# A change to a kernel

A Trainium2 kernel in raw Bass. Each change is traced through the code before it is run; then its result is given, and at the end why.

## The inputs

The reference program's inputs, by name, type and shape:

~~~text
x: float32 [64, 64, 1024]
itok_B_3_7: int32 [64]
itok_B_4_50: int32 [64]
L0_cond_A: float32 [8, 1024, 16]
L0_cond_B: float32 [8, 16, 1024]
L0_ffn_W_base: float32 [1024, 1024]
L0_ffn_b_base: float32 [1024]
L0_ffn_lora_A: float32 [16, 8, 1024]
L0_ffn_lora_B: float32 [16, 1024, 8]
L0_ffn_router_W: float32 [16, 1024]
L0_ffn_router_b: float32 [16]
L0_ffn_domain_prior: float32 [16]
L0_ffn_active: int32 [4]
L1_cond_A: float32 [64, 1024, 16]
L1_cond_B: float32 [64, 16, 1024]
L1_ffn_W: float32 [1024, 1024]
L1_ffn_b: float32 [1024]
L1_ffn_A: float32 [4, 8, 1024]
L1_ffn_Bm: float32 [4, 1024, 8]
L1_ffn_Wr: float32 [4, 1024]
~~~

## The kernel

This version passes the check below. Parts that the changes do not touch are left out, as marked.

~~~python
from contextlib import ExitStack
import concourse.bass as bass
from concourse import mybir
F32 = mybir.dt.float32
F32R = mybir.dt.float32r
BF16 = mybir.dt.bfloat16
I32 = mybir.dt.int32
ALU = mybir.AluOpType
ACT = mybir.ActivationFunctionType
AX = mybir.AxisListType
P = 128
D = 1024
KT = D // P
SEQS = 64
LEN = 64
RANK = 16
GROUP = 8
STEPS = SEQS // GROUP
TOK = GROUP * LEN
HALF = TOK // 2
HSEQ = GROUP // 2
HR_ = HSEQ * RANK
ADAPT0 = 8
EXP = 4
ER = 8
LR = EXP * ER
FC = EXP * (ER + 1)
HC = P + LR + 2
CH = 4
KC = KT // CH
TT = TOK // P
SLOT = KT * RANK
PACK = KT * (2 * ER + 1) + 2
SLOTS = 2 * CH
SPARE = SLOTS - 1
WRING = 3
WIDE = D + FC
WIDE_PARTS = ((slice(0, 384), 0), (slice(768, WIDE), 1), (slice(384, 768), 2))
F_PART = 1
F_AT = D - 768
QUARTERS = (2, 3, 0, 1)
EPS = 1e-12
# ... lines 43 to 46 left out
def two_layer_adapter_lora(nc, x_in, id0_row, all_ids, a0, b0_tab, ab1_tab, w0, w1, exp0, exp0_rows,
                           exp1_in, exp1_rows, bias, identity, marks, out):
    with ExitStack() as ctx:
        def sb(name, shape, dt=F32):
            return ctx.enter_context(nc.sbuf_tensor(name, shape, dt))
        def split(name, shape):
            return sb(name + "_hi", shape, F32R), sb(name + "_lo", shape, F32R)
        def sem(name):
            return ctx.enter_context(nc.semaphore(name))
        def bank(name):
            return ctx.enter_context(nc.psum_tensor(name, [P, 512], F32))
        xraw = [sb(f"xraw{i}", [P, KT, TOK]) for i in range(2)]
        slots = [t[:, KC * i:KC * (i + 1), :].rearrange("p k t -> p (k t)") for t in xraw for i in range(CH)]
        xs = split("xs", [P, KT, HALF])
        abraw = sb("abraw", [P, GROUP, 2, SLOT])
        b0raw = sb("b0raw", [P, GROUP, SLOT])
        bst = split("bst", [P, KT, 4, HR_])
        a1s = split("a1s", [P, KT, GROUP * RANK])
# ... lines 65 to 77 left out
        f0s = sb("f0s", [P, 2, FC], F32R)
        f1s = sb("f1s", [P, 2, 2, FC], F32R)
        lp = sb("lp", [P, TT * P + HR_])
        lg = sb("lg", [P, TT, EXP])
        mx = sb("mx", [P, TT])
        ex = sb("ex", [P, TT, EXP])
        rs = sb("rs", [P, 2, TT])
        ident = sb("ident", [P, P])
# ... lines 86 to 88 left out
        idi = sb("idi", [P, 2, STEPS], I32)
        idf = sb("idf", [P, 2, STEPS])
        ids = sb("ids", [1, 2 * SEQS + EXP], I32)
        cb = sb("cb", [P, 2, EXP])
        bia = sb("bia", [P, 2, KT])
        bsum = sb("bsum", [P, KT])
        hr_hi, hr_lo = hr[:, :, 0, :], hr[:, :, 1, :]
        exp1_hi, exp1_lo = (w[:, :, D:WIDE] for w in w1s)
        zs = hsb[:].rearrange("p a n -> p (a n)")[:, 0:TT * FC].rearrange("p (j e c) -> p j e c", j=TT, e=EXP)
        a0raw = m0f = rows_raw = slots[SPARE]
        w0raw = [slots[k] if k < SPARE else slots[CH - 1] for k in range(KT)]
        w1raw = [slots[CH + k % WRING] for k in range(KT)]
        exp0_raw = lp[:, 0:EXP * PACK].rearrange("p (e n) -> p e n", e=EXP)
        exp0_zl = exp0_raw[:, :, 0:KT * (ER + 1)].rearrange("p e (k c) -> p e k c", k=KT)
        exp0_cols = exp0_raw[:, :, KT * (ER + 1):PACK - 2].rearrange("p e (k r) -> p e k r", k=KT)
        exp0_routerb, exp0_prior = exp0_raw[:, :, PACK - 2], exp0_raw[:, :, PACK - 1]
        exp0s = tuple(t[:, 0:KT * FC].rearrange("p (k c) -> p k c", c=FC) for t in c0s)
        exp1_raw = cm[:, 0:KT * FC].rearrange("p (k c) -> p k c", c=FC)
        w0s = tuple(w[:, :, 0:D] for w in w1s)
        ps_p, ps_s, ps_z, ps_h, ps_t = (bank(n) for n in ("ps_p", "ps_s", "ps_z", "ps_h", "ps_t"))
        ps_d = [bank(f"ps_d{i}") for i in range(3)]
        ids_in, ident_in, marks_in, exp0_in, exp1_sem, rows_in, a0_in = (
            sem(n) for n in ("ids_in", "ident_in", "marks_in", "exp0_in", "exp1_in", "rows_in", "a0_in"))
        w0_in = [sem(f"w0_in{i}") for i in range(KT)]
        w1_in = [sem(f"w1_in{i}") for i in range(WRING)]
        x_in_sem = [sem(f"x_in{i}") for i in range(CH)]
        gathered = sem("gathered")
        stored = [sem(f"stored{i}") for i in range(CH)]
        init_done = sem("init_done")
        a0_hi, a0_lo, small_hi, small_lo, rows_hi, rows_lo = (
            sem(n) for n in ("a0_hi", "a0_lo", "small_hi", "small_lo", "rows_hi", "rows_lo"))
        w0_hi, w0_lo, w1_hi, w1_lo = (
            sem(n) for n in ("w0_hi", "w0_lo", "w1_hi", "w1_lo"))
        m0_done, m0_hi, m0_copy, m0_lo, m0t_done, m0t_hi, m0t_lo = (
            sem(n) for n in ("m0_done", "m0_hi", "m0_copy", "m0_lo", "m0t_done", "m0t_hi", "m0t_lo"))
        f0_done, f0_hi, f0_lo, bias_step, ln_done = (
            sem(n) for n in ("f0_done", "f0_hi", "f0_lo", "bias_step", "ln_done"))
        x_hi, x_lo, x_lo_dve, x_used = (sem(n) for n in ("x_hi", "x_lo", "x_lo_dve", "x_used"))
        b_hi, b_lo, a_hi, a_lo = (sem(n) for n in ("b_hi", "b_lo", "a_hi", "a_lo"))
# ... lines 128 to 138 left out
        def steps(eng, body, apart=1):
            body(0, 0, False)
            with eng.Fori(0, (STEPS - 1 - apart) // 2) as turn:
                for u in range(2):
                    body(2 * turn + (u + 1), (u + 1) % 2, False)
            for g in range(STEPS - apart, STEPS):
                body(g, g % 2, g == STEPS - 1)
        def b_quarter(tensor, q):
            return tensor[:, :, q, :].rearrange("p k (b r) -> p b k r", b=HSEQ)
        def b_raw(q):
            seqs = slice(0, HSEQ) if q >= 2 else slice(HSEQ, GROUP)
            raw = abraw[:, seqs, 0, :] if q in (1, 2) else b0raw[:, seqs, :]
            return raw.rearrange("p b (k r) -> p b k r", k=KT)
        a_raw = abraw[:, :, 1, :].rearrange("p b (k r) -> p b k r", k=KT)
        def after_step(eng, signal, count):
            if not (isinstance(count, int) and count == 0):
                eng.wait_ge(signal, count)
        @block.sync
        def _(sp):
            def load_x(g, par, i):
                sp.dma_start(xraw[par][:, KC * i:KC * (i + 1), :],
                             x_in[bass.ds(g, 1), :, KC * i:KC * (i + 1), :]
                             .rearrange("a p k t -> p (a k) t")).then_inc(x_in_sem[i], 16)
            def pick(g):
                return [(sp.value_load(ids[0:1, bass.ds(g * GROUP + b, 1)], min_val=0, max_val=ADAPT0 - 1),
                         sp.value_load(ids[0:1, bass.ds(g * GROUP + (SEQS + b), 1)],
                                       min_val=0, max_val=SEQS - 1)) for b in range(GROUP)]
            def gather(picks, seqs):
                for b in seqs:
                    n0, n1 = picks[b]
                    sp.dma_start(b0raw[:, b, :],
                                 b0_tab[bass.ds(n0, 1)].rearrange("a p n -> p (a n)")).then_inc(gathered, 16)
                    sp.dma_start(abraw[:, b, :, :].rearrange("p a n -> p (a n)"),
                                 ab1_tab[bass.ds(n1, 1)].rearrange("a p n -> p (a n)")).then_inc(gathered, 16)
            def expert(e):
                return sp.value_load(ids[0:1, 2 * SEQS + e:2 * SEQS + e + 1], min_val=0, max_val=15)
            sp.dma_start(ids[:], all_ids).then_inc(ids_in, 16)
            sp.dma_start(a0raw, a0).then_inc(a0_in, 16)
            for k in range(SPARE):
                sp.dma_start(w0raw[k], w0[k]).then_inc(w0_in[k], 16)
            sp.wait_ge(ids_in, 16)
            experts = [expert(e) for e in range(EXP)]
            for e, n in enumerate(experts):
                sp.dma_start(exp0_raw[:, e, :], exp0[bass.ds(n, 1)].rearrange("a p n -> p (a n)")
                             ).then_inc(exp0_in, 16)
            picks = pick(0)
            sp.wait_ge(w0_lo, CH)
            sp.dma_start(w0raw[SPARE], w0[SPARE]).then_inc(w0_in[SPARE], 16)
            sp.dma_start(ident[:], identity).then_inc(ident_in, 16)
            gather(picks, range(HSEQ))
            load_x(0, 0, 0)
            gather(picks, range(HSEQ, GROUP))
            load_x(0, 0, 1)
            sp.dma_start(exp1_raw.rearrange("p k c -> p (k c)"), exp1_in).then_inc(exp1_sem, 16)
            sp.dma_start(bia[:], bias).then_inc(exp1_sem, 16)
            load_x(0, 0, 2)
            sp.wait_ge(w0_lo, KT)
            load_x(0, 0, CH - 1)
            sp.dma_start(mark[:], marks).then_inc(marks_in, 16)
            sp.dma_start(idi[:], id0_row).then_inc(marks_in, 16)
            for k in range(KT):
                if k >= WRING:
                    sp.wait_ge(w1_lo, k - WRING + 1)
                sp.dma_start(w1raw[k], w1[k]).then_inc(w1_in[k % WRING], 16)
                if k == 4:
                    sp.wait_ge(m0t_done, 1)
                    for e, n in enumerate(experts):
                        r0 = E0ROWS[0].start + e * ER
                        sp.dma_start(rows_raw[r0:r0 + ER, :],
                                     exp0_rows[bass.ds(n, 1)].rearrange("a r o -> (a r) o")
                                     ).then_inc(rows_in, 16)
                    sp.dma_start(rows_raw[E1ROWS[0], :], exp1_rows).then_inc(rows_in, 16)
            picks = pick(1)
            sp.wait_ge(b_lo, 4)
            sp.wait_ge(a_lo, 1)
            gather(picks, range(GROUP))
            for i in range(CH):
                if i == 0:
                    sp.wait_ge(w1_lo, KT)
                if i == CH - 1:
                    sp.wait_ge(rows_lo, 2)
                load_x(1, 1, i)
            def body(g, par, last):
                ahead = not (isinstance(g, int) and g >= STEPS - 2)
# ... lines 223 to 236 left out
                if ahead:
                    sp.wait_ge(stored[CH - 1], 16 * g + 16)
                    load_x(g + 2, par, CH - 1)
            steps(sp, body, 3)
# ... lines 241 to 243 left out
        def _(pe):
            def product(acc, left, right, first=True, final=True):
                (lh, ll), (rh, rl) = left, right
                pe.matmul(acc, lh, rh, start=first, stop=False, skip_group_check=True)
                pe.matmul(acc, lh, rl, start=False, stop=False, skip_group_check=True)
                return pe.matmul(acc, ll, rh, start=False, stop=final, skip_group_check=True)
            def stacked(acc, high, low, right, first=True, final=True):
                n = right.shape[-1]
                pe.matmul(acc, high, right.rearrange("p a n -> p (a n)"), start=first, stop=False,
                          skip_group_check=True)
                return pe.matmul(acc[:, 0:n], low, right[:, 0, :], start=False, stop=final,
                                 skip_group_check=True)
            def part(pair, *index):
                return tuple(t[index] for t in pair)
            ALL = slice(None)
            def project(g, half):
                if half == 0:
                    pe.wait_ge(b_lo, 4 * g + 4)
                    after_step(pe, cm_done, g)
                for kc in range(CH):
                    first_step = isinstance(g, int) and g == 0
                    if half == 0 or first_step:
                        pe.wait_ge(x_lo, (CH * half if first_step else 6 * g + 2) + kc + 1)
                    elif kc % 2 == 0:
                        pe.wait_ge(x_lo, 6 * g + 6 + kc // 2 + 1)
                    else:
                        pe.wait_ge(x_lo_dve, 2 * g + (kc // 2 - 1))
                    for k in range(KC * kc, KC * (kc + 1)):
                        cols = tuple(t[:, k, 2 - 2 * half:4 - 2 * half, :].rearrange("p a n -> p (a n)")
                                     for t in bst)
                        mm = product(ps_p[:, half * HALF:(half + 1) * HALF], cols, part(xs, ALL, k, ALL),
                                     k == 0, k == KT - 1)
                    mm.then_inc(x_used, 1)
            pe.wait_ge(a0_lo, 1)
            for k in range(KT):
                pe.wait_ge(w0_lo, k + 1)
                for h in range(2):
                    mm = product(ps_d[h][:], part(a1s, ALL, k, ALL),
                                 tuple(w[:, k, h * 512:(h + 1) * 512] for w in w0s), k == 0, k == KT - 1)
            mm.then_inc(m0_done, 1)
            pe.wait_ge(small_lo, 1)
            for k in range(KT):
                mm = product(ps_z[:, 0:FC], part(a1s, ALL, k, ALL), part(exp0s, ALL, k, ALL),
                             k == 0, k == KT - 1)
            mm.then_inc(f0_done, 1)
            pe.wait_ge(m0_copy, 2)
            pe.wait_ge(ident_in, 16)
            for k in range(KT):
                to = ps_d[2] if k < KT // 2 else ps_t
                mm = pe.transpose(to[:, (k % 4) * P:(k % 4 + 1) * P], m0f[:, k * P:(k + 1) * P], ident[:])
            mm.then_inc(m0t_done, 1)
            project(0, 0)
            project(0, 1)
            pe.wait_ge(m0t_lo, 2)
            pe.wait_ge(small_lo, 4)
            pe.wait_ge(init_done, 2)
            def body(g, par, last):
                after_step(pe, h_sum, 2 * g)
                for k in range(KT):
                    high, low = (t[:, k, 1:3, :].rearrange("p a n -> p (a n)") for t in bst)
                    mm = stacked(ps_h[:, 0:2 * HC], high, low, hr[:, k, :, :],
                                 k == 0, k == KT - 1)
                mm.then_inc(h_done, 1)
                pe.wait_ge(sel_built, 2 * g + 2)
                pe.wait_ge(c0_lo, g + 1)
                after_step(pe, c1_done, g)
                for half in range(2):
                    cols = slice(half * HALF, (half + 1) * HALF)
                    pe.matmul(ps_s[:, cols], sel[:, half, :], c0s[0][:, cols], start=True, stop=False,
                              skip_group_check=True)
                    mm = pe.matmul(ps_s[:, cols], sel[:, half, :], c0s[1][:, cols], start=False, stop=True,
                                   skip_group_check=True)
                mm.then_inc(sel_done, 1)
                def wide(n):
                    cols, at = WIDE_PARTS[n]
                    for k in range(KT):
                        if isinstance(g, int) and g == 0 and n == 0:
                            pe.wait_ge(w1_lo, k + 1)
                        mm = product(ps_d[at][:, 0:cols.stop - cols.start], part(a1s, ALL, k, ALL),
                                     part(w1s, ALL, k, cols), k == 0, k == KT - 1)
                    mm.then_inc(m1_done, 1)
                def route(layer, coefs, weights):
                    for j in range(TT):
                        high, low = part(coefs, ALL, slice(j * P, (j + 1) * P))
                        mm = stacked(ps_z[:, j * 2 * FC:(j + 1) * 2 * FC], high, low,
                                     weights[:, j // 2, :, :] if layer else weights[:])
                    mm.then_inc(z_done, 1)
                def turn():
                    for j in range(TT):
                        at = j * P + (j // 2) * HR_
                        mm = pe.transpose(ps_t[:, j * P:(j + 1) * P], lp[:, at:at + P], ident[:])
                    mm.then_inc(t_done, 1)
                pe.wait_ge(a_lo, g + 1)
                after_step(pe, d_out, KT * g)
# ... lines 338 to 342 left out
                pe.wait_ge(k1_lo, g + 1)
                pe.wait_ge(f0_lo, 1)
                after_step(pe, l_done, 2 * g)
                route(0, k1, f0s)
# ... lines 347 to 353 left out
                for half in range(2):
                    cols = slice(half * HALF, (half + 1) * HALF)
                    mm = product(ps_s[:, cols], part(hls, ALL, half, ALL), part(k2, ALL, cols), False, True)
                mm.then_inc(q_done, 1)
                if not last:
                    project(g + 1, 0)
# ... lines 360 to 366 left out
                def from_layer0(m):
                    product(ps_d[m % 3][:], part(m0s, ALL, slice(m * P, (m + 1) * P)), part(k1, ALL, ALL),
                            True, False)
# ... lines 370 to 373 left out
                for m in range(KT):
# ... lines 375 to 377 left out
                    for half in range(2):
                        cols = slice(half * HALF, (half + 1) * HALF)
                        mm = product(ps_d[m % 3][:, cols], part(m1x, ALL, half, slice(m * P, (m + 1) * P)),
                                     part(k2, ALL, cols), False, True)
                    mm.then_inc(d_done, 1)
            steps(pe, body)
        @block.scalar
        def _(act):
            def copy(dst, src):
                return act.activation(dst, src, ACT.Copy)
            def split_x(g, par, half, chunks=range(CH)):
                n = 2 * g + half
                for i in chunks:
                    act.wait_ge(x_in_sem[i], 16 * g + 16)
                    if not (isinstance(n, int) and n == 0):
                        act.wait_ge(x_used, CH * n + (i + 1 - CH))
                    copy(xs[0][:, KC * i:KC * (i + 1), :],
                         xraw[par][:, KC * i:KC * (i + 1), half * HALF:(half + 1) * HALF]).then_inc(x_hi, 1)
            def split_b(g):
                act.wait_ge(gathered, 16 * 2 * GROUP * (g + 1))
                for q in QUARTERS:
                    copy(b_quarter(bst[0], q), b_raw(q)).then_inc(b_hi, 1)
            def split_a(g):
                act.wait_ge(gathered, 16 * 2 * GROUP * (g + 1))
                copy(a1s[0][:].rearrange("p k (b r) -> p b k r", b=GROUP), a_raw).then_inc(a_hi, 1)
            def c0_high(g):
                act.wait_ge(cm_done, g + 1)
                copy(c0s[0][:], cm[:]).then_inc(c0_hi, 1)
            act.wait_ge(a0_in, 16)
            copy(a1s[0][:].rearrange("p k n -> p (k n)"), a0raw).then_inc(a0_hi, 1)
            for k in range(KT):
                act.wait_ge(w0_in[k], 16)
                copy(w0s[0][:, k, :], w0raw[k]).then_inc(w0_hi, 1)
                if k == 6:
                    act.wait_ge(exp0_in, 16 * EXP)
                    copy(exp0s[0].rearrange("p k (e c) -> p e k c", e=EXP), exp0_zl).then_inc(small_hi, 1)
                    copy(hr_hi[:, :, P:P + LR].rearrange("p k (e r) -> p e k r", e=EXP), exp0_cols
                         ).then_inc(small_hi, 1)
            act.wait_ge(bias_step, 1)
            act.activation(cb[:, 1, :], cb[:, 0, :], ACT.Ln).then_inc(ln_done, 1)
            act.activation(ex[:, 0, :], cb[:, 0, :], ACT.Exp)
            act.wait_ge(m0_done, 1)
            act.wait_ge(a0_lo, 1)
            for h in range(2):
                copy(m0f[:, h * 512:(h + 1) * 512], ps_d[h][:]).then_inc(m0_copy, 1)
                copy(m0s[0][:, h * 512:(h + 1) * 512], ps_d[h][:]).then_inc(m0_hi, 1)
            act.wait_ge(f0_done, 1)
            copy(f0s[:, 0, :], ps_z[:, 0:FC]).then_inc(f0_hi, 1)
            split_b(0)
            act.wait_ge(m0t_done, 1)
            for h, src in enumerate((ps_d[2], ps_t)):
                copy(hr_hi[:, 4 * h:4 * h + 4, 0:P], src[:].rearrange("p (k n) -> p k n", n=P)
                     ).then_inc(m0t_hi, 1)
            split_x(0, 0, 0)
            act.wait_ge(exp1_sem, 32)
            copy(exp1_hi, exp1_raw).then_inc(small_hi, 1)
            copy(hr_hi[:, :, P + LR:P + LR + 1], bia[:, 0, :].rearrange("p (k a) -> p k a", a=1)
                 ).then_inc(small_hi, 1)
            split_a(0)
            for k in range(KT):
                act.wait_ge(w1_in[k % WRING], 16 * (k // WRING + 1))
                copy(w1s[0][:, k, 0:D], w1raw[k]).then_inc(w1_hi, 1)
                if k < CH:
                    split_x(0, 0, 1, [k])
                if k == 5:
                    c0_high(0)
            act.wait_ge(rows_in, 16 * (EXP + 1))
            for half in range(2):
                copy(m1x[0][L0ROWS[half], half, :], rows_raw[L0ROWS[0], :]).then_inc(rows_hi, 1)
            def body(g, par, last):
                act.wait_ge(h_sum, 2 * g + 2)
                copy(hsb[:, 1, HR_:HR_ + LR], hsb[:, 1, 0:LR]).then_inc(h_copied, 1)
                act.wait_ge(sel_done, g + 1)
                copy(k1[0][:], ps_s[:]).then_inc(k1_hi, 1)
                def wide_high(n):
                    cols, at = WIDE_PARTS[n]
                    width = min(cols.stop, D) - cols.start
                    act.wait_ge(m1_done, 3 * g + n + 1)
                    for half in range(2):
                        if n == F_PART:
                            copy(f1s[L1ROWS[half], half, 0, :], ps_d[at][L1ROWS[half], F_AT:F_AT + FC])
                        copy(m1x[0][L1ROWS[half], half, cols.start:cols.start + width],
                             ps_d[at][L1ROWS[half], 0:width]).then_inc(m1_hi, 1)
                def coef_high(layer):
                    act.wait_ge(t_done, 2 * g + layer + 1)
                    for half in range(2):
                        rows, cols = (E0ROWS, E1ROWS)[layer][half], slice(half * HALF, (half + 1) * HALF)
                        copy(k2[0][rows, cols], ps_t[rows, cols]).then_inc(l_hi, 1)
                def softmax_exp(layer):
                    act.wait_ge(sm_step, 9 * g + 4 * layer + 3)
                    act.activation(ex[:], lg[:], ACT.Exp).then_inc(exp_done, 1)
                wide_high(0)
                act.wait_ge(ht_done, g + 1)
                copy(hts[0][:], ps_t[:, 0:P]).then_inc(ht_hi, 1)
                for half in range(2):
                    rows = E0ROWS[half]
                    copy(hls[0][rows, half, :], ps_t[rows, P:2 * P]).then_inc(ht_hi, 1)
                softmax_exp(0)
                if not last:
                    split_b(g + 1)
                    split_x(g + 1, 1 - par, 0)
                wide_high(1)
                coef_high(0)
                wide_high(2)
                act.wait_ge(c1_done, g + 1)
                for half in range(2):
                    cols = slice(half * HALF, (half + 1) * HALF)
                    copy(k2[0][L1ROWS[half], cols], cm[L1ROWS[half], cols]).then_inc(c1_hi, 1)
                if not last:
                    split_x(g + 1, 1 - par, 1)
                softmax_exp(1)
# ... lines 489 to 491 left out
                if not last:
                    c0_high(g + 1)
            steps(act, body)
        @block.vector
        def _(dve):
            def low(dst, whole, high):
                return dve.tensor_tensor(dst, whole, high.bitcast(F32), ALU.subtract)
            def masked(g):
                dve.wait_ge(x_used, 2 * CH * (g + 1))
                dve.tensor_tensor(cm[:].rearrange("p (a t) -> p a t", a=2),
                                  ps_p[:].rearrange("p (a t) -> p a t", a=2), mask, ALU.mult).then_inc(cm_done, 1)
            def select(g):
                after_step(dve, sel_done, g)
                for half in range(2):
                    dve.tensor_scalar(sel[:, half, :], adapter_of, idf[:, half, bass.ds(g, 1)], None,
                                      ALU.is_equal).then_inc(sel_built, 1)
            def c0_low(g):
                dve.wait_ge(c0_hi, g + 1)
                low(c0s[1][:], cm[:], c0s[0][:]).then_inc(c0_lo, 1)
            def split_b(g):
                for n, q in enumerate(QUARTERS):
                    dve.wait_ge(b_hi, 4 * g + n + 1)
                    low(b_quarter(bst[1], q), b_raw(q), b_quarter(bst[0], q)).then_inc(b_lo, 1)
            def split_x_odd(g, par):
                for i in (1, 3):
                    dve.wait_ge(x_hi, 2 * CH * g + CH + i + 1)
                    low(xs[1][:, KC * i:KC * (i + 1), :], xraw[par][:, KC * i:KC * (i + 1), HALF:],
                        xs[0][:, KC * i:KC * (i + 1), :]).then_inc(x_lo_dve, 1)
            for t in (*hls, f1s, *k2):
                dve.memset(t[:].bitcast(F32), 0.0)
            dve.memset(hr[:, :, :, HC - 1:HC].bitcast(F32), 0.0)
            dve.memset(hsb[:, 1, :], 0.0).then_inc(init_done, 1)
            dve.wait_ge(a0_hi, 1)
            low(a1s[1][:].rearrange("p k n -> p (k n)"), a0raw, a1s[0][:].rearrange("p k n -> p (k n)")
                ).then_inc(a0_lo, 1)
            for k in range(KT):
                dve.wait_ge(w0_hi, k + 1)
                low(w0s[1][:, k, :], w0raw[k], w0s[0][:, k, :]).then_inc(w0_lo, 1)
                if k == 6:
                    dve.wait_ge(small_hi, 2)
                    low(exp0s[1].rearrange("p k (e c) -> p e k c", e=EXP), exp0_zl,
                        exp0s[0].rearrange("p k (e c) -> p e k c", e=EXP)).then_inc(small_lo, 1)
                    low(hr_lo[:, :, P:P + LR].rearrange("p k (e r) -> p e k r", e=EXP), exp0_cols,
                        hr_hi[:, :, P:P + LR].rearrange("p k (e r) -> p e k r", e=EXP)).then_inc(small_lo, 1)
                    dve.tensor_scalar(cb[:, 0, :], exp0_prior, EPS, None, ALU.add).then_inc(bias_step, 1)
            for h in range(2):
                dve.wait_ge(m0_hi, h + 1)
                low(m0s[1][:, h * 512:(h + 1) * 512], ps_d[h][:], m0s[0][:, h * 512:(h + 1) * 512]
                    ).then_inc(m0_lo, 1)
            dve.wait_ge(f0_hi, 1)
            low(f0s[:, 1, :], ps_z[:, 0:FC], f0s[:, 0, :]).then_inc(f0_lo, 1)
            split_b(0)
            for h, src in enumerate((ps_d[2], ps_t)):
                dve.wait_ge(m0t_hi, h + 1)
                low(hr_lo[:, 4 * h:4 * h + 4, 0:P], src[:].rearrange("p (k n) -> p k n", n=P),
                    hr_hi[:, 4 * h:4 * h + 4, 0:P]).then_inc(m0t_lo, 1)
            dve.wait_ge(small_hi, 4)
            low(exp1_lo, exp1_raw, exp1_hi).then_inc(small_lo, 1)
            low(hr_lo[:, :, P + LR:P + LR + 1], bia[:, 0, :].rearrange("p (k a) -> p k a", a=1),
                hr_hi[:, :, P + LR:P + LR + 1]).then_inc(small_lo, 1)
            dve.tensor_tensor(bsum[:], bia[:, 0, :], bia[:, 1, :], ALU.add).then_inc(bias_step, 1)
            dve.wait_ge(ln_done, 1)
            dve.tensor_tensor(cb[:, 0, :], cb[:, 1, :], exp0_routerb, ALU.add).then_inc(bias_step, 1)
            dve.wait_ge(bias_step, 3)
            dve.memset(lp[:], 0.0).then_inc(init_done, 1)
            dve.wait_ge(marks_in, 32)
            dve.tensor_copy(idf[:], idi[:]).then_inc(bias_step, 1)
            for k in range(KT):
                dve.wait_ge(w1_hi, k + 1)
                low(w1s[1][:, k, 0:D], w1raw[k], w1s[0][:, k, 0:D]).then_inc(w1_lo, 1)
                if k == 5:
                    dve.wait_ge(bias_step, 4)
                    masked(0)
                    select(0)
                    c0_low(0)
            dve.wait_ge(rows_hi, 2)
            for half in range(2):
                low(m1x[1][L0ROWS[half], half, :], rows_raw[L0ROWS[0], :], m1x[0][L0ROWS[0], 0, :]
                    ).then_inc(rows_lo, 1)
            dve.wait_ge(init_done, 2)
            def body(g, par, last):
                whole = hsb[:].rearrange("p a n -> p (a n)")
                dve.wait_ge(h_done, g + 1)
                for half in range(2):
                    dve.tensor_reduce(whole[L1ROWS[half], 0:HC],
                                      ps_h[L1ROWS[1 - half], 0:2 * HC].rearrange("p (a n) -> p n a", a=2),
                                      AX.X, ALU.add).then_inc(h_sum, 1)
                dve.wait_ge(k1_hi, g + 1)
                low(k1[1][:], ps_s[:], k1[0][:]).then_inc(k1_lo, 1)
                def wide_low(n):
                    cols, at = WIDE_PARTS[n]
                    width = min(cols.stop, D) - cols.start
                    to = slice(cols.start, cols.start + width)
                    for half in range(2):
                        dve.wait_ge(m1_hi, 6 * g + 2 * n + half + 1)
                        low(m1x[1][L1ROWS[half], half, to], ps_d[at][L1ROWS[half], 0:width],
                            m1x[0][L1ROWS[half], half, to]).then_inc(m1_lo, 1)
                        if n == F_PART:
                            low(f1s[L1ROWS[half], half, 1, :], ps_d[at][L1ROWS[half], F_AT:F_AT + FC],
                                f1s[L1ROWS[half], half, 0, :]).then_inc(f1_lo, 1)
                def coef_low(layer):
                    for half in range(2):
                        rows, cols = (E0ROWS, E1ROWS)[layer][half], slice(half * HALF, (half + 1) * HALF)
                        dve.wait_ge(l_hi, 4 * g + 2 * layer + half + 1)
                        low(k2[1][rows, cols], ps_t[rows, cols], k2[0][rows, cols]).then_inc(l_lo, 1)
                def softmax(layer):
                    at = 9 * g + (4 if layer else 0)
                    dve.wait_ge(z_done, 2 * g + layer + 1)
                    dve.tensor_reduce(zs, ps_z[:, 0:TT * 2 * FC].rearrange("p (j a e c) -> p j e c a", j=TT,
                                                                           a=2, e=EXP),
                                      AX.X, ALU.add).then_inc(z_sum, 1)
                    dve.wait_ge(z_sum, 2 * g + layer + 1)
                    logits = zs[:, :, :, ER]
                    if layer == 0:
                        dve.tensor_tensor(lg[:], logits, cb[:, 0:1, :].to_broadcast([P, TT, EXP]), ALU.add
                                          ).then_inc(sm_step, 1)
                        dve.wait_ge(sm_step, at + 1)
                        logits = lg[:]
                    dve.tensor_reduce(mx[:], logits, AX.X, ALU.max).then_inc(sm_step, 1)
                    dve.wait_ge(sm_step, at + 2)
                    dve.tensor_tensor(lg[:], logits,
                                      mx[:].rearrange("p (j a) -> p j a", a=1).to_broadcast([P, TT, EXP]),
                                      ALU.subtract).then_inc(sm_step, 1)
                    dve.wait_ge(exp_done, 2 * g + layer + 1)
                    dve.tensor_reduce(rs[:, 0, :], ex[:], AX.X, ALU.add).then_inc(sm_step, 1)
                    dve.wait_ge(sm_step, at + 4)
                    dve.reciprocal(rs[:, 1, :], rs[:, 0, :]).then_inc(sm_step, 1)
                    dve.wait_ge(sm_step, at + 5)
                    dve.scalar_tensor_tensor(out=lg[:], in0=ex[:], scalar=2.0,
                                             in1=rs[:, 1, :].rearrange("p (j a) -> p j a", a=1)
                                             .to_broadcast([P, TT, EXP]),
                                             op0=ALU.mult, op1=ALU.mult).then_inc(alpha_done, 1)
                    dve.wait_ge(alpha_done, 2 * g + layer + 1)
                    to = lp[:, HR_:HR_ + TT * P].rearrange("p (j e r) -> p j e r", j=TT, r=ER)[
                        :, :, layer * EXP:(layer + 1) * EXP, :]
                    dve.tensor_tensor(to, zs[:, :, :, 0:ER],
                                      lg[:].rearrange("p j (e a) -> p j e a", a=1)
                                      .to_broadcast([P, TT, EXP, ER]), ALU.mult).then_inc(l_done, 1)
                wide_low(0)
                dve.wait_ge(ht_hi, 3 * g + 3)
                low(hts[1][:], ps_t[:, 0:P], hts[0][:])
                for half in range(2):
                    rows = E0ROWS[half]
                    ins = low(hls[1][rows, half, :], ps_t[rows, P:2 * P], hls[0][rows, half, :])
                ins.then_inc(ht_lo, 1)
                softmax(0)
                if not last:
                    split_b(g + 1)
                wide_low(1)
                coef_low(0)
                dve.wait_ge(q_done, g + 1)
                q = ps_s[:].rearrange("p (a t) -> p a t", a=2)
                dve.scalar_tensor_tensor(out=q, in0=q, scalar=hb, in1=mask,
                                         op0=ALU.add, op1=ALU.mult).then_inc(qm_done, 1)
                dve.wait_ge(qm_done, g + 1)
                dve.tensor_tensor(cm[:], cm[:], ps_s[:], ALU.add).then_inc(c1_done, 1)
                for half in range(2):
                    cols = slice(half * HALF, (half + 1) * HALF)
                    dve.wait_ge(c1_hi, 2 * g + half + 1)
                    low(k2[1][L1ROWS[half], cols], cm[L1ROWS[half], cols], k2[0][L1ROWS[half], cols]
                        ).then_inc(c1_lo, 1)
                wide_low(2)
                if not last:
                    split_x_odd(g + 1, 1 - par)
# ... lines 656 to 659 left out
                for m in range(KT):
                    dve.wait_ge(d_done, KT * g + m + 1)
                    dve.scalar_tensor_tensor(out=xraw[par][:, m, :], in0=ps_d[m % 3][:],
                                             scalar=bsum[:, m:m + 1], in1=xraw[par][:, m, :],
                                             op0=ALU.add, op1=ALU.add).then_inc(d_out, 1)
                    if not last and m == 1:
                        select(g + 1)
# ... lines 667 to 670 left out
        def _(pool):
            def low(dst, whole, high):
                return pool.tensor_tensor(dst, whole, high.bitcast(F32), ALU.subtract)
            def split_x(g, par, half, chunks):
                for i in chunks:
                    pool.wait_ge(x_hi, 2 * CH * g + CH * half + i + 1)
                    low(xs[1][:, KC * i:KC * (i + 1), :],
                        xraw[par][:, KC * i:KC * (i + 1), half * HALF:(half + 1) * HALF],
                        xs[0][:, KC * i:KC * (i + 1), :]).then_inc(x_lo, 1)
            def split_a(g):
                pool.wait_ge(a_hi, g + 1)
                low(a1s[1][:].rearrange("p k (b r) -> p b k r", b=GROUP), a_raw,
                    a1s[0][:].rearrange("p k (b r) -> p b k r", b=GROUP)).then_inc(a_lo, 1)
            split_x(0, 0, 0, range(CH))
            split_a(0)
            split_x(0, 0, 1, range(CH))
            def body(g, par, last):
                if not last:
                    split_x(g + 1, 1 - par, 0, range(CH))
                    split_x(g + 1, 1 - par, 1, (0, 2))
                    split_a(g + 1)
            steps(pool, body)
def kernel(x, itok_B_3_7, itok_B_4_50, L0_cond_A, L0_cond_B, L0_ffn_W_base, L0_ffn_b_base, L0_ffn_lora_A,
# ... lines 694 to 698 left out
    x, id0, id1, A0, B0, W0, b0, EA, EB, RW, Rb, prior, active, A1, B1, W1, b1, LA, LB, WR = (
        np.asarray(a) for a in (
            x, itok_B_3_7, itok_B_4_50, L0_cond_A, L0_cond_B, L0_ffn_W_base, L0_ffn_b_base, L0_ffn_lora_A,
            L0_ffn_lora_B, L0_ffn_router_W, L0_ffn_router_b, L0_ffn_domain_prior, L0_ffn_active, L1_cond_A,
            L1_cond_B, L1_ffn_W, L1_ffn_b, L1_ffn_A, L1_ffn_Bm, L1_ffn_Wr))
    def tiles(a):
        return np.swapaxes(a.reshape(*a.shape[:-1], KT, P), -1, -2)
# ... lines 706 to 730 left out
        "exp1_in": tiles(np.concatenate([LA, WR[:, None, :]], axis=1)).transpose(2, 3, 0, 1).reshape(P, -1),
        "exp1_rows": LB.transpose(0, 2, 1).reshape(LR, D),
        "bias": tiles(np.stack([b0, b1])).transpose(1, 0, 2),
# ... lines 734 to 738 left out
    for name, a in named.items():
        a = np.ascontiguousarray(a)
        arrays[name] = a
        args.append(nc.dram_tensor(name, a.shape, mybir.dt.from_np(a.dtype), kind="ExternalInput").ap())
    out = nc.dram_tensor("out", (STEPS, P, KT, TOK), F32, kind="ExternalOutput").ap()
# ... lines 744 to 748 left out
~~~

## The check

Each version is built for the chip and then run in the instruction-level simulator with its race detector on. The run must end, and the outputs must be finite and agree with the reference within bounds. A version can fail by a data race, a semaphore race, a deadlock, NaN or inf, wrong values, a read of memory that it has not written, or a refusal by the build. The simulator fills memory that was never written with NaN and refuses most reads of bytes that still belong to an earlier tile. The race detector takes semaphore waits and drains, with what follows from them, as order. Queue order serves between TensorE's matmuls and transposes, except in the row-tile case below; on another engine it does not order a compute instruction's write after an earlier compute instruction's read, whatever the distance. It also counts as data races, when nothing orders them, two engines on one PSUM bank and 32-partition quadrant, reads included; two matmuls from different row tiles of one tiling mode into one bank and quadrant; and two Pool instructions in which different Q7 cores both read or both write the same 16 partitions, the cores being counted from each operand's start partition. A wait on an engine's compute instruction covers its earlier compute instructions. Most reads of SBUF or PSUM bytes last written under another tensor's name are refused, padding included.

## Change 1, to the kernel above

~~~diff
--- before.py
+++ after.py
@@ -95,8 +95,9 @@
         hr_hi, hr_lo = hr[:, :, 0, :], hr[:, :, 1, :]
         exp1_hi, exp1_lo = (w[:, :, D:WIDE] for w in w1s)
         zs = hsb[:].rearrange("p a n -> p (a n)")[:, 0:TT * FC].rearrange("p (j e c) -> p j e c", j=TT, e=EXP)
-        a0raw = m0f = rows_raw = slots[SPARE]
-        w0raw = [slots[k] if k < SPARE else slots[CH - 1] for k in range(KT)]
+        a0raw = b0raw[:].rearrange("p b n -> p (b n)")
+        w0raw = slots
+        m0f = rows_raw = slots[SPARE]
         w1raw = [slots[CH + k % WRING] for k in range(KT)]
         exp0_raw = lp[:, 0:EXP * PACK].rearrange("p (e n) -> p e n", e=EXP)
         exp0_zl = exp0_raw[:, :, 0:KT * (ER + 1)].rearrange("p e (k c) -> p e k c", k=KT)
@@ -104,6 +105,7 @@
         exp0_routerb, exp0_prior = exp0_raw[:, :, PACK - 2], exp0_raw[:, :, PACK - 1]
         exp0s = tuple(t[:, 0:KT * FC].rearrange("p (k c) -> p k c", c=FC) for t in c0s)
         exp1_raw = cm[:, 0:KT * FC].rearrange("p (k c) -> p k c", c=FC)
+        a0s = a1s
         w0s = tuple(w[:, :, 0:D] for w in w1s)
         ps_p, ps_s, ps_z, ps_h, ps_t = (bank(n) for n in ("ps_p", "ps_s", "ps_z", "ps_h", "ps_t"))
         ps_d = [bank(f"ps_d{i}") for i in range(3)]
@@ -159,10 +161,11 @@
                 sp.dma_start(xraw[par][:, KC * i:KC * (i + 1), :],
                              x_in[bass.ds(g, 1), :, KC * i:KC * (i + 1), :]
                              .rearrange("a p k t -> p (a k) t")).then_inc(x_in_sem[i], 16)
+            def values(first, count, limit):
+                return nc.values_load_multi_w_load_instructions(
+                    ids[0:1, bass.ds(first, count)], (mybir.EngineType.SP,), min_val=0, max_val=limit - 1)[1]
             def pick(g):
-                return [(sp.value_load(ids[0:1, bass.ds(g * GROUP + b, 1)], min_val=0, max_val=ADAPT0 - 1),
-                         sp.value_load(ids[0:1, bass.ds(g * GROUP + (SEQS + b), 1)],
-                                       min_val=0, max_val=SEQS - 1)) for b in range(GROUP)]
+                return tuple(zip(values(g * GROUP, GROUP, ADAPT0), values(g * GROUP + SEQS, GROUP, SEQS)))
             def gather(picks, seqs):
                 for b in seqs:
                     n0, n1 = picks[b]
@@ -170,36 +173,34 @@
                                  b0_tab[bass.ds(n0, 1)].rearrange("a p n -> p (a n)")).then_inc(gathered, 16)
                     sp.dma_start(abraw[:, b, :, :].rearrange("p a n -> p (a n)"),
                                  ab1_tab[bass.ds(n1, 1)].rearrange("a p n -> p (a n)")).then_inc(gathered, 16)
-            def expert(e):
-                return sp.value_load(ids[0:1, 2 * SEQS + e:2 * SEQS + e + 1], min_val=0, max_val=15)
             sp.dma_start(ids[:], all_ids).then_inc(ids_in, 16)
             sp.dma_start(a0raw, a0).then_inc(a0_in, 16)
-            for k in range(SPARE):
+            for k in range(KT):
                 sp.dma_start(w0raw[k], w0[k]).then_inc(w0_in[k], 16)
             sp.wait_ge(ids_in, 16)
-            experts = [expert(e) for e in range(EXP)]
-            for e, n in enumerate(experts):
-                sp.dma_start(exp0_raw[:, e, :], exp0[bass.ds(n, 1)].rearrange("a p n -> p (a n)")
-                             ).then_inc(exp0_in, 16)
             picks = pick(0)
-            sp.wait_ge(w0_lo, CH)
-            sp.dma_start(w0raw[SPARE], w0[SPARE]).then_inc(w0_in[SPARE], 16)
             sp.dma_start(ident[:], identity).then_inc(ident_in, 16)
-            gather(picks, range(HSEQ))
-            load_x(0, 0, 0)
-            gather(picks, range(HSEQ, GROUP))
-            load_x(0, 0, 1)
-            sp.dma_start(exp1_raw.rearrange("p k c -> p (k c)"), exp1_in).then_inc(exp1_sem, 16)
-            sp.dma_start(bia[:], bias).then_inc(exp1_sem, 16)
-            load_x(0, 0, 2)
-            sp.wait_ge(w0_lo, KT)
-            load_x(0, 0, CH - 1)
+            sp.wait_ge(a0_lo, 1)
+            for i in range(CH):
+                gather(picks, range(2 * i, 2 * i + 2))
+                sp.wait_ge(w0_lo, i + 1)
+                load_x(0, 0, i)
             sp.dma_start(mark[:], marks).then_inc(marks_in, 16)
             sp.dma_start(idi[:], id0_row).then_inc(marks_in, 16)
-            for k in range(KT):
-                if k >= WRING:
+            experts = values(2 * SEQS, EXP, 16)
+            for k in range(KT):
+                if k < WRING:
+                    sp.wait_ge(w0_lo, CH + k + 1)
+                else:
                     sp.wait_ge(w1_lo, k - WRING + 1)
                 sp.dma_start(w1raw[k], w1[k]).then_inc(w1_in[k % WRING], 16)
+                if k == 0:
+                    for e, n in enumerate(experts):
+                        sp.dma_start(exp0_raw[:, e, :], exp0[bass.ds(n, 1)].rearrange("a p n -> p (a n)")
+                                     ).then_inc(exp0_in, 16)
+                if k == 1:
+                    sp.dma_start(exp1_raw.rearrange("p k c -> p (k c)"), exp1_in).then_inc(exp1_sem, 16)
+                    sp.dma_start(bia[:], bias).then_inc(exp1_sem, 16)
                 if k == 4:
                     sp.wait_ge(m0t_done, 1)
                     for e, n in enumerate(experts):
@@ -278,14 +279,9 @@
             for k in range(KT):
                 pe.wait_ge(w0_lo, k + 1)
                 for h in range(2):
-                    mm = product(ps_d[h][:], part(a1s, ALL, k, ALL),
+                    mm = product(ps_d[h][:], part(a0s, ALL, k, ALL),
                                  tuple(w[:, k, h * 512:(h + 1) * 512] for w in w0s), k == 0, k == KT - 1)
             mm.then_inc(m0_done, 1)
-            pe.wait_ge(small_lo, 1)
-            for k in range(KT):
-                mm = product(ps_z[:, 0:FC], part(a1s, ALL, k, ALL), part(exp0s, ALL, k, ALL),
-                             k == 0, k == KT - 1)
-            mm.then_inc(f0_done, 1)
             pe.wait_ge(m0_copy, 2)
             pe.wait_ge(ident_in, 16)
             for k in range(KT):
@@ -293,6 +289,11 @@
                 mm = pe.transpose(to[:, (k % 4) * P:(k % 4 + 1) * P], m0f[:, k * P:(k + 1) * P], ident[:])
             mm.then_inc(m0t_done, 1)
             project(0, 0)
+            pe.wait_ge(small_lo, 1)
+            for k in range(KT):
+                mm = product(ps_z[:, 0:FC], part(a0s, ALL, k, ALL), part(exp0s, ALL, k, ALL),
+                             k == 0, k == KT - 1)
+            mm.then_inc(f0_done, 1)
             project(0, 1)
             pe.wait_ge(m0t_lo, 2)
             pe.wait_ge(small_lo, 4)
@@ -404,36 +405,34 @@
                 act.wait_ge(cm_done, g + 1)
                 copy(c0s[0][:], cm[:]).then_inc(c0_hi, 1)
             act.wait_ge(a0_in, 16)
-            copy(a1s[0][:].rearrange("p k n -> p (k n)"), a0raw).then_inc(a0_hi, 1)
+            copy(a0s[0][:].rearrange("p k n -> p (k n)"), a0raw).then_inc(a0_hi, 1)
             for k in range(KT):
                 act.wait_ge(w0_in[k], 16)
                 copy(w0s[0][:, k, :], w0raw[k]).then_inc(w0_hi, 1)
-                if k == 6:
-                    act.wait_ge(exp0_in, 16 * EXP)
-                    copy(exp0s[0].rearrange("p k (e c) -> p e k c", e=EXP), exp0_zl).then_inc(small_hi, 1)
-                    copy(hr_hi[:, :, P:P + LR].rearrange("p k (e r) -> p e k r", e=EXP), exp0_cols
-                         ).then_inc(small_hi, 1)
-            act.wait_ge(bias_step, 1)
-            act.activation(cb[:, 1, :], cb[:, 0, :], ACT.Ln).then_inc(ln_done, 1)
-            act.activation(ex[:, 0, :], cb[:, 0, :], ACT.Exp)
             act.wait_ge(m0_done, 1)
-            act.wait_ge(a0_lo, 1)
             for h in range(2):
                 copy(m0f[:, h * 512:(h + 1) * 512], ps_d[h][:]).then_inc(m0_copy, 1)
                 copy(m0s[0][:, h * 512:(h + 1) * 512], ps_d[h][:]).then_inc(m0_hi, 1)
-            act.wait_ge(f0_done, 1)
-            copy(f0s[:, 0, :], ps_z[:, 0:FC]).then_inc(f0_hi, 1)
-            split_b(0)
             act.wait_ge(m0t_done, 1)
             for h, src in enumerate((ps_d[2], ps_t)):
                 copy(hr_hi[:, 4 * h:4 * h + 4, 0:P], src[:].rearrange("p (k n) -> p k n", n=P)
                      ).then_inc(m0t_hi, 1)
+            split_b(0)
             split_x(0, 0, 0)
+            act.wait_ge(exp0_in, 16 * EXP)
+            copy(exp0s[0].rearrange("p k (e c) -> p e k c", e=EXP), exp0_zl).then_inc(small_hi, 1)
+            copy(hr_hi[:, :, P:P + LR].rearrange("p k (e r) -> p e k r", e=EXP), exp0_cols
+                 ).then_inc(small_hi, 1)
             act.wait_ge(exp1_sem, 32)
             copy(exp1_hi, exp1_raw).then_inc(small_hi, 1)
             copy(hr_hi[:, :, P + LR:P + LR + 1], bia[:, 0, :].rearrange("p (k a) -> p k a", a=1)
                  ).then_inc(small_hi, 1)
+            act.wait_ge(f0_done, 1)
+            copy(f0s[:, 0, :], ps_z[:, 0:FC]).then_inc(f0_hi, 1)
             split_a(0)
+            act.wait_ge(bias_step, 1)
+            act.activation(cb[:, 1, :], cb[:, 0, :], ACT.Ln).then_inc(ln_done, 1)
+            act.activation(ex[:, 0, :], cb[:, 0, :], ACT.Exp)
             for k in range(KT):
                 act.wait_ge(w1_in[k % WRING], 16 * (k // WRING + 1))
                 copy(w1s[0][:, k, 0:D], w1raw[k]).then_inc(w1_hi, 1)
@@ -473,10 +472,10 @@
                     rows = E0ROWS[half]
                     copy(hls[0][rows, half, :], ps_t[rows, P:2 * P]).then_inc(ht_hi, 1)
                 softmax_exp(0)
+                wide_high(1)
                 if not last:
                     split_b(g + 1)
                     split_x(g + 1, 1 - par, 0)
-                wide_high(1)
                 coef_high(0)
                 wide_high(2)
                 act.wait_ge(c1_done, g + 1)
@@ -522,33 +521,32 @@
             dve.memset(hr[:, :, :, HC - 1:HC].bitcast(F32), 0.0)
             dve.memset(hsb[:, 1, :], 0.0).then_inc(init_done, 1)
             dve.wait_ge(a0_hi, 1)
-            low(a1s[1][:].rearrange("p k n -> p (k n)"), a0raw, a1s[0][:].rearrange("p k n -> p (k n)")
+            low(a0s[1][:].rearrange("p k n -> p (k n)"), a0raw, a0s[0][:].rearrange("p k n -> p (k n)")
                 ).then_inc(a0_lo, 1)
             for k in range(KT):
                 dve.wait_ge(w0_hi, k + 1)
                 low(w0s[1][:, k, :], w0raw[k], w0s[0][:, k, :]).then_inc(w0_lo, 1)
-                if k == 6:
-                    dve.wait_ge(small_hi, 2)
-                    low(exp0s[1].rearrange("p k (e c) -> p e k c", e=EXP), exp0_zl,
-                        exp0s[0].rearrange("p k (e c) -> p e k c", e=EXP)).then_inc(small_lo, 1)
-                    low(hr_lo[:, :, P:P + LR].rearrange("p k (e r) -> p e k r", e=EXP), exp0_cols,
-                        hr_hi[:, :, P:P + LR].rearrange("p k (e r) -> p e k r", e=EXP)).then_inc(small_lo, 1)
-                    dve.tensor_scalar(cb[:, 0, :], exp0_prior, EPS, None, ALU.add).then_inc(bias_step, 1)
             for h in range(2):
                 dve.wait_ge(m0_hi, h + 1)
                 low(m0s[1][:, h * 512:(h + 1) * 512], ps_d[h][:], m0s[0][:, h * 512:(h + 1) * 512]
                     ).then_inc(m0_lo, 1)
-            dve.wait_ge(f0_hi, 1)
-            low(f0s[:, 1, :], ps_z[:, 0:FC], f0s[:, 0, :]).then_inc(f0_lo, 1)
-            split_b(0)
             for h, src in enumerate((ps_d[2], ps_t)):
                 dve.wait_ge(m0t_hi, h + 1)
                 low(hr_lo[:, 4 * h:4 * h + 4, 0:P], src[:].rearrange("p (k n) -> p k n", n=P),
                     hr_hi[:, 4 * h:4 * h + 4, 0:P]).then_inc(m0t_lo, 1)
+            split_b(0)
+            dve.wait_ge(small_hi, 2)
+            low(exp0s[1].rearrange("p k (e c) -> p e k c", e=EXP), exp0_zl,
+                exp0s[0].rearrange("p k (e c) -> p e k c", e=EXP)).then_inc(small_lo, 1)
+            low(hr_lo[:, :, P:P + LR].rearrange("p k (e r) -> p e k r", e=EXP), exp0_cols,
+                hr_hi[:, :, P:P + LR].rearrange("p k (e r) -> p e k r", e=EXP)).then_inc(small_lo, 1)
+            dve.tensor_scalar(cb[:, 0, :], exp0_prior, EPS, None, ALU.add).then_inc(bias_step, 1)
             dve.wait_ge(small_hi, 4)
             low(exp1_lo, exp1_raw, exp1_hi).then_inc(small_lo, 1)
             low(hr_lo[:, :, P + LR:P + LR + 1], bia[:, 0, :].rearrange("p (k a) -> p k a", a=1),
                 hr_hi[:, :, P + LR:P + LR + 1]).then_inc(small_lo, 1)
+            dve.wait_ge(f0_hi, 1)
+            low(f0s[:, 1, :], ps_z[:, 0:FC], f0s[:, 0, :]).then_inc(f0_lo, 1)
             dve.tensor_tensor(bsum[:], bia[:, 0, :], bia[:, 1, :], ALU.add).then_inc(bias_step, 1)
             dve.wait_ge(ln_done, 1)
             dve.tensor_tensor(cb[:, 0, :], cb[:, 1, :], exp0_routerb, ALU.add).then_inc(bias_step, 1)
@@ -635,9 +633,9 @@
                     ins = low(hls[1][rows, half, :], ps_t[rows, P:2 * P], hls[0][rows, half, :])
                 ins.then_inc(ht_lo, 1)
                 softmax(0)
+                wide_low(1)
                 if not last:
                     split_b(g + 1)
-                wide_low(1)
                 coef_low(0)
                 dve.wait_ge(q_done, g + 1)
                 q = ps_s[:].rearrange("p (a t) -> p a t", a=2)
~~~

### Trace

1. The hunks in order.
 - `a0raw` becomes a view of `b0raw`; `w0raw` becomes all eight `slots`; `m0f` and `rows_raw` stay on slot 7.
 - `a0s = a1s` is only a name.
 - SP `values` and `pick` change how `ids` is loaded into registers.
 - SP prologue: all w0 loads go first, gathers wait on `a0_lo`, x chunks wait on `w0_lo`, and the exp0, exp1 and bias loads move into the w1 loop.
 - PE: the f0 product on `ps_z` moves behind `project(0, 0)`.
 - ACT prologue: the `small_hi` copies, `f0s` copy, `split_b(0)`, and the Ln and Exp on `cb` move later; a wait on `a0_lo` goes.
 - ACT body: `wide_high(1)` precedes `split_b` and `split_x`.
 - DVE prologue: matching moves of exp0, `cb`, f0 and `split_b(0)`.
 - DVE body: `wide_low(1)` precedes `split_b`.

2. Does a0 fit and survive in `b0raw`? SLOT = 8*16 = 128, so a row holds 8*128 = 1024 floats, the width of `a1s`. ACT reads it into `a0_hi`, and DVE reads it after `wait_ge(a0_hi, 1)` and signals `a0_lo`. The gathers overwrite it after `sp.wait_ge(a0_lo, 1)`, which covers both reads. The tensor name is `b0raw` throughout.

3. Slots. A slot is 2*512 = 1024 floats. `load_x(0, 0, i)` overwrites slot i after `w0_lo >= i+1`: i=0 waits for 1, i=3 for 4. DVE's low of w0 k=i is then complete, and it had waited for ACT's copy. w1 k=0,1,2 write slots 4,5,6 after `w0_lo` 5,6,7, the last readers of those slots. k=3 returns to slot 4 after `w1_lo >= 1`, and k=7 goes to slot 5 after `w1_lo >= 5`, where k=4 was its previous user. These orders hold.

4. Slot 7: w0[7] is last read by DVE for `w0_lo` = 8. PE waits for 8 before its k=7 products, then signals `m0_done`, and ACT writes `m0f` after that. The rows are loaded after `m0t_done`, so the transposes have read `m0f`; DVE does not read it. The removed ACT wait on `a0_lo` is implied by `m0_done`.

5. Does f0 still read a0's split? PE runs f0 after `project(0, 0)`, which touches `bst`, `xs` and `ps_p`. ACT calls `split_a(0)` after `act.wait_ge(f0_done, 1)`, so the high half of `a1s` is overwritten only after f0. Pool's low half waits for `a_hi`. `exp0s` occupies `c0s` columns 0 to 287; `c0_high(0)` also comes after the `f0_done` wait. `small_lo >= 1` orders PE after both halves of `exp0s`. On `ps_z`, ACT copies after `f0_done` and DVE reads after `f0_hi`.

6. Prologue deadlock? PE project(0,0) needs `b_lo` 4 and `x_lo` 4. ACT `split_b(0)` needs 16 loads, 256 on `gathered`, issued after `a0_lo` and, from the fifth load on, after `w0_lo` values; these need only the a0 and w0 loads. SP issues exp0 after `w0_lo` 5 and exp1 after 6, without needing w1 progress. ACT then reaches `small_hi` 4, DVE gives `small_lo`, PE gives `f0_done`, and ACT continues. `bias_step` 1 comes from DVE before its wait for `small_hi` 4. ACT's k-th `split_x(0, 0, 1, [k])` waits for `x_used >= k+1`, supplied by `project(0, 0)`. No cycle appears.

7. The `lp` bytes: exp0 uses 4*138 = 552 of 576 columns. DVE's memset of `lp` follows `bias_step` 3, which covers DVE's own earlier reads, and ACT's reads are covered by `small_hi` 2. exp1 uses 288 columns of `cm`, read by DVE before `masked(0)`; ACT's read is covered by `small_hi`, and DVE's by `bias_step` 4.

8. The Ln/Exp pair. ACT now runs:
 `act.wait_ge(bias_step, 1)`
 `act.activation(cb[:, 1, :], cb[:, 0, :], ACT.Ln).then_inc(ln_done, 1)`
 `act.activation(ex[:, 0, :], cb[:, 0, :], ACT.Exp)`
 The Exp reads `cb[:, 0, :]` and has no increment of its own. DVE later runs `dve.wait_ge(ln_done, 1)` and then `dve.tensor_tensor(cb[:, 0, :], cb[:, 1, :], exp0_routerb, ALU.add)`, which writes those same four columns. Is DVE's write ordered behind the Exp?

9. `ln_done` is raised by Ln, the instruction before the Exp, so it covers Ln and earlier work only. In the old order ACT did the Exp before `m0_copy`, `m0_hi`, `f0_hi`, `m0t_hi` and `small_hi` 3 and 4. DVE waited for `m0_hi` and the others before its cb write, and those covered the Exp. In the new order the DVE waits before the write are `m0_hi`, `m0t_hi`, `b_hi`, `small_hi` 2 and 4, `f0_hi` and `ln_done`. Every ACT instruction that signals the first five groups now precedes Ln. The first ACT signals behind the Exp are `a_hi`? No: `split_a(0)` also precedes Ln. They are the `w1_hi` and `x_hi` increments in the w1 loop.

10. DVE waits for `w1_hi` only after the cb write, after the `lp` memset and the `idf` copy. No third engine carries the order back either, since nothing behind the Exp is awaited by DVE before the write. Thus ACT's read and DVE's write of `cb[:, 0, :]` are unordered. The Trainium skill's architecture page states that engines run independent streams tied only by semaphores; so ACT's queue order gives DVE nothing. All deciding lines are printed.

11. The body. ACT's `wide_high(1)` needs `m1_done` 3g+2, and DVE's `wide_low(1)` needs `m1_hi` 6g+3 and 6g+4; both moved together, so the order of increments stays consistent. The PE lines placing `wide(1)` are left out. The ids helper's lowering is not printed; its ranges 0..7, 64..71 and 128..131 lie inside the 132 entries of `ids`.

12. Weighing: slot reuse, `b0raw` reuse and f0 close. The missing order between Exp and the cb write exists on every schedule and lies in the prologue, ahead of any output comparison. The forecast is a data race on `cb[:, 0, :]`; a builder objection to the new register loads is the lesser possibility.

Verdict before the run: it fails with a data race (chance of passing: 4 in 100).

### Result

The version failed with a data race.

~~~text
RaceCondition: Single-core race (core 0)
WRITE(cb) without proper synchronization with prior op READ(cb) which is Activation instruction #31, but this WRITE is only synchronized with Activation instructions through #30.
Prior Instruction I-3138 : ACT Activation out=[dt.float32@ex_set:[[16, 128], [1, 4]]] in=[dt.float32@cb_set:[[8, 128], [1, 4]], 0, 1, 0] func=ActivationFunctionType.Exp 
Current Instruction I-3558 : DVE TensorTensor wait:S[ln_done]>=1 out=[dt.float32@cb_set:[[8, 128], [1, 4]]] in=[dt.float32@cb_set+4:[[8, 128], [1, 4]], dt.float32@lp_set+136:[[576, 128], [138, 4]]] op=AluOpType.add  update:S[bias_step]++1
~~~

## Trying a fix

Steps 8 to 10 found this fault. The message's READ is ACT Exp, instruction #31, on `cb[:, 0, :]`; the DVE add that writes it waits `ln_done` >= 1, raised by Ln, #30. The increment has to move onto Exp, which also covers Ln.

~~~diff
--- before.py
+++ after.py
@@ -432,6 +432,6 @@
             split_a(0)
             act.wait_ge(bias_step, 1)
-            act.activation(cb[:, 1, :], cb[:, 0, :], ACT.Ln).then_inc(ln_done, 1)
-            act.activation(ex[:, 0, :], cb[:, 0, :], ACT.Exp)
+            act.activation(cb[:, 1, :], cb[:, 0, :], ACT.Ln)
+            act.activation(ex[:, 0, :], cb[:, 0, :], ACT.Exp).then_inc(ln_done, 1)
             for k in range(KT):
                 act.wait_ge(w1_in[k % WRING], 16 * (k // WRING + 1))
~~~

DVE's existing wait on `ln_done` now covers both ACT reads of `cb[:, 0, :]` and Ln's write of `cb[:, 1, :]`. The count stays 1, and Exp needs nothing beyond the `bias_step` wait already passed, so no cycle arises. The remaining risk is a later fault hidden by this one, in slot reuse or in the left-out lines of the body; the printed orders for both appear closed. Chance of passing: 88 in 100.

The patched version passed the check.

The run confirms that raising `ln_done` on Exp closes the race and that no second fault hid behind it in the simulator; the patched version was not run on a chip. This cures the fault: DVE's add waits for Exp's read, and only that unsafe overlap is given up. "The increment has to move" is too strong: a second increment on Exp, with DVE waiting for 2, would order it as well. So would issuing the Exp before the Ln, with the increment left on the Ln.

## Why change 1 failed

The deciding rule comes from the stated check: a wait on a compute instruction covers that instruction and earlier compute instructions on its engine, not later ones. The Trainium skill's architecture overview agrees that engines synchronise only through semaphores.

Before the change the Exp stood ahead of ACT signals such as `m0_hi` and `f0_hi`, which DVE awaited before its write.

On a chip the reordering is possible, but in the printed code `ex[:, 0, :]` from this Exp is never used: `act.activation(ex[:], lg[:], ACT.Exp)` rewrites it before DVE reads it. No output would likely suffer; not run.

The trace in hindsight. Steps 8 to 10 decided it, and their conclusion holds. Two lists in step 9 are inexact: DVE never waits on `m0_copy`, and DVE also waits on `a0_hi` and `w0_hi` before the write, both raised ahead of the Ln. Counting ACT's printed prologue activations gives 29 before the Ln, which agrees with the message. Step 11 is incomplete: it tests only `pick(0)` and the experts, while `pick(1)` reads 8 to 15 and 72 to 79, also inside 132 entries. That step also rested on left-out PE lines and the unprinted lowering of the register helper. The patched version, with only the place of the `ln_done` increment altered, passed, so in the simulator the slot reuse, `b0raw`, the f0 move, the prologue waits and the register loads raised no fault when run together. The trace named no second fault.

To carry over. When an instruction without an increment is moved later on its engine, list the later signals that used to cover it. Then check that another engine's overwrite of its input, or use of its output, is still ordered after it, directly or through other engines, by a signal raised on it or on a compute instruction or an explicit drain behind it. A semaphore raised by the instruction just before it does not count.
